# A change to a kernel

A Trainium2 kernel in raw Bass. Each change is traced through the code before it is run; then its result is given, and at the end why.

## The inputs

The reference program's inputs, by name, type and shape:

~~~text
x: float32 [2, 512, 128]
ctx_768: float32 [2, 32, 96]
L0_attn_W_attn: float32 [128, 384]
L0_attn_b_attn: float32 [384]
L0_attn_W_proj: float32 [128, 128]
L0_attn_b_proj: float32 [128]
L0_xattn_Wq: float32 [128, 1024]
L0_xattn_Wk: float32 [96, 1024]
L0_xattn_Wv: float32 [96, 1024]
L0_xattn_Wo: float32 [1024, 128]
L0_xattn_bo: float32 [128]
L0_ffn_router_w: float32 [8, 128]
L0_ffn_gate_w: float32 [8, 352, 128]
L0_ffn_up_w: float32 [8, 352, 128]
L0_ffn_down_w: float32 [8, 128, 352]
~~~

## The kernel

This version passes the check below. Parts that the changes do not touch are left out, as marked.

~~~python
from contextlib import ExitStack
import concourse.bass as bass
from concourse import mybir
F32 = mybir.dt.float32
BF16 = mybir.dt.bfloat16
I32 = mybir.dt.int32
ALU = mybir.AluOpType
ACT = mybir.ActivationFunctionType
AX = mybir.AxisListType
P = 128
B, T, D = 2, 512, 128
QT = T // P
NT = B * QT
H, DH = 16, 8
GH = 4
NG = B * H // GH
GPB = H // GH
SC = 9 * DH
MP = 2
SA = SC + MP
VW = 32
CT, CW = 32, 96
XH, XD = 16, 64
XC = XH * XD // P
XS = XH * CT
E, I = 8, 352
IC = 3
IR = I - 2 * P
PW = 2 * D + 1
RR = 32
STRIPS = P // RR
NU = (NT * P + E * (RR - 1)) // RR
NS = -(-NU // STRIPS)
READS = ((0, 1), (1, 3), (3, 6), (6, NS))
FILLS = 5
WARM_AGAIN = 3
WARM_LATER = 20
WARM = 12
YB = 4
EPS = 1e-5
LN3_LAG = 4
TA = 5
ROUND = float(1 << 23)
UNITS = 12
KU = 2 * QT
CONST_W = 3 * P + NS * STRIPS + E + NT
def max_units():
    units = []
    for qt in reversed(range(QT)):
        heads = {3: 1, 2: 1, 1: 2, 0: 2}[qt]
        units += [(qt, j, heads) for j in range(0, GH, heads)]
    return units
def decoder_layer(nc, x, ctx_t, w_attn, b_attn_qk, b_attn_v, w_proj, b_proj, wq_t, wk, wv, wo, bo,
                  router_t, gate_up, down, consts, out):
    units = max_units()
    assert len(units) == UNITS
    with ExitStack() as ctx:
        def sb(name, shape, dt=F32):
            return ctx.enter_context(nc.sbuf_tensor(name, shape, dt))
        def sem(name):
            return ctx.enter_context(nc.semaphore(name))
        q_parts_dram = nc.dram_tensor("q_parts_dram", (B, 3, DH, H, T), BF16, kind="Internal").ap()
        k_parts_dram = nc.dram_tensor("k_parts_dram", (B, 5, DH, H, T), BF16, kind="Internal").ap()
        routed_dram = nc.dram_tensor("routed_dram", (NS * P, PW), F32, kind="Internal").ap()
        cst = sb("cst", [P, CONST_W])
        ident = cst[:, 0:P]
        o0 = 3 * P
        unit_index = cst[:, o0:o0 + NS * STRIPS]
# ... lines 69 to 88 left out
        xn_t = sb("xn_t", [P, B, T])
        stat = sb("stat", [P, 3, NT, 6])
        mv = sb("mv", [P, 3, NT, 2])
        var_eps = sb("var_eps", [P, 2, NT])
# ... lines 93 to 129 left out
        a_sb = sb("a_sb", [P, B, XS])
        bm_sb = sb("bm_sb", [P, B, 4, D])
        attn_t = xn[:, 0:QT, :].rearrange("p t d -> p (t d)")
        xn2 = xn[:, QT:NT, :]
        xn2_t = xn_t
        xn3_t = sb("xn3_t", [P, P])
        x1 = sb("x1", [P, NT, D])
        xm = sb("xm", [P, 2, XH])
        xe = sb("xe", [P, 2, XS])
        xp = sb("xp", [P, 2, XS])
        xs_sum = sb("xs_sum", [P, 2, XH])
        xp_t = sb("xp_t", [P, 2, XS])
        row = sb("row", [P, NT, PW])
        xn3, x2 = row[:, :, 0:D], row[:, :, D:2 * D]
        row_token = row[:, :, 2 * D].bitcast(I32)
        logit_max = sb("logit_max", [P, NT])
# ... lines 146 to 153 left out
        shift = sb("shift", [P, E])
        beyond = sb("beyond", [P, NT - TA, E])
        slot_e = sb("slot_e", [P, NT, E])
        slot_f = sb("slot_f", [P, NT])
# ... lines 158 to 162 left out
        empty_row = sb("empty_row", [P, PW])
        routed_t = sb("routed_t", [P, 2, P])
        act_gate = sb("act_gate", [P, 2, I])
        hidden = sb("hidden", [P, 2, I])
        warm = sb("warm", [P, T], BF16)
        warm_act = sb("warm_act", [P, 1])
        ps = ctx.enter_context(nc.psum_tensor("ps", [P, 8, T], F32))
        names = """x0_in x1_in warm_ready ln1_sums w_attn_in bias_in const_in ctx_in wkv_in wqo_in proj_in xbias_in
            router_in experts_in const_ready ones_ready dve_chain pool_chain ln1_stats rstd1
            xn_ready xn_tr xn_t_ready qk_mm v_mm v_ready full_ready hi_ready rest_ready mid_ready
            low_ready parts_out0 parts_out1 stack0_first stack0_in stack1_first stack1_in ones_in
            kt_mm kt_read vt_mm vt_read kv_blk_zero a_mm a_read bm_mm bm_read unit_ready unit_read
            mparts_ready m_tr m_t_ready m_rows_even m_rows_odd st_ready exp_done masked pv_done
            o_copied o_tr attn_ready attn_tr attn_t_ready x1_mm x1_ready ln2_stats xn2_ready xn2_tr
            xn2_t_ready xs_mm ln2_sums ln3_sums xmax_ready xsum_ready xsub_ready xexp_done
            xinv_ready xp_ready xp_tr xp_t_ready x2_mm x2_ready ln3_stats xn3_ready xn3_tr
            xn3_t_ready logits_mm chosen_ready counts_mm slot_ready experts_known zero_ready
            zero_out scattered routed_in0 routed_in1 routed_in2 routed_in3 routed_tr routed_t_ready
            gate_mm up_mm silu_done hidden_ready hidden_tr hidden_t_ready y_mm y_ready out_done0
            out_done1 out_done2 out_done3 units_counted beyond_found old_slots beyond_chosen
            shift_known units_placed unit_batch_known bm_ready rstd2 rstd3 vg_ready xb_ready
            gate_up_copied down_copied last_down_copied""".split()
        s = {n: sem(n) for n in names}
        block = ctx.enter_context(nc.Block())
        def bank(n):
            return ps[:, n, :]
        def logits(lo, hi):
            return bank(5 if lo < TA else 1)[:, lo * E:hi * E]
        S_BANK = (0, 1)
        ST_BANK = (2, 4)
        O_BANK = 6
        MISC = 7
        PREP_BANK = (0, 6)
        def tile_offsets(engine, which, n, most):
            registers = [engine.alloc_register(f"offset{which}_{n}_{j}") for j in range(STRIPS)]
            engine.load(registers, unit_expert[0:1, which, STRIPS * n:STRIPS * (n + 1)])
            return [engine.snap(reg, donate=True, min_val=0, max_val=most) for reg in registers]
        @block.sync
        def _(sp):
            sp.dma_start(x_sb[:, 0:QT, :], x[0].rearrange("(t p) d -> p t d", p=P)).then_inc(s["x0_in"], 16)
            sp.dma_start(cst[:], consts).then_inc(s["const_in"], 16)
            sp.dma_start(w_attn_sb[:], w_attn).then_inc(s["w_attn_in"], 16)
            sp.dma_start(x_sb[:, QT:NT, :], x[1].rearrange("(t p) d -> p t d", p=P)).then_inc(s["x1_in"], 16)
            sp.dma_start(ctx_sb[:], ctx_t).then_inc(s["ctx_in"], 16)
            sp.dma_start(wk_sb, wk).then_inc(s["wkv_in"], 16)
            sp.dma_start(wv_sb, wv).then_inc(s["wkv_in"], 16)
            sp.dma_start(wq_sb, wq_t.rearrange("(c p) d -> p c d", p=P)).then_inc(s["wqo_in"], 16)
            sp.dma_start(wo_sb, wo.rearrange("(c p) d -> p c d", p=P)).then_inc(s["wqo_in"], 16)
            def max_rows(i):
                sp.wait_ge(s["m_t_ready"], i + 1)
                for c in range(MP):
                    sp.dma_start(qs[SC + c:SC + c + 1, GH * i:GH * (i + 1), :],
                                 m_t[GH * c:GH * (c + 1), :]).then_inc(s["m_rows_odd" if i % 2 else "m_rows_even"], 16)
            for b in range(B):
                out_sem = s[f"parts_out{b}"]
                for p, ready in enumerate(("hi_ready", "mid_ready", "low_ready")):
                    for w, dst in ((0, q_parts_dram), (1, k_parts_dram)):
                        sp.wait_ge(s[ready], 2 * b + w + 1)
                        if w == 1 and p < 2:
                            sp.dma_start(dst[b, p:p + 4:3].rearrange("c d h t -> (d h) c t"),
                                         part[:, w, p, b, :].unsqueeze(1).to_broadcast([P, 2, T])).then_inc(out_sem, 16)
                        else:
                            sp.dma_start(dst[b, p], part[:, w, p, b, :]).then_inc(out_sem, 16)
                sp.wait_ge(out_sem, 16 * 6)
# ... lines 227 to 254 left out
        def _(act):
            def copy(dst, src):
                return nc.scalar.activation(dst, src, ACT.Copy)
            act.dma_start(b_qk_sb[:], b_attn_qk).then_inc(s["bias_in"], 16)
            act.dma_start(b_v_sb[:], b_attn_v.partition_broadcast(P)).then_inc(s["bias_in"], 16)
            act.wait_ge(s["warm_ready"], 1)
            nc.scalar.activation(warm_act[:], warm[:, 0:1], ACT.Exp)
            def transposed(b):
                act.wait_ge(s["xn_tr"], b + 1)
                copy(xn_t[:, b, :], bank(b)).then_inc(s["xn_t_ready"], 1)
            def qk_parts(b):
                act.wait_ge(s["bias_in"], 32)
                for w in range(2):
                    n = 2 * b + w
                    act.wait_ge(s["qk_mm"], n + 1)
                    nc.scalar.activation(full[:, w, b, :], bank(2 + w), ACT.Identity,
                                         bias=b_qk_sb[:, w:w + 1]).then_inc(s["full_ready"], 1)
                    nc.scalar.activation(part[:, w, 0, b, :], bank(2 + w), ACT.Identity,
                                         bias=b_qk_sb[:, w:w + 1]).then_inc(s["hi_ready"], 1)
                for w in range(2):
                    act.wait_ge(s["rest_ready"], 2 * b + w + 1)
                    copy(part[:, w, 1, b, :], rest[:, w, b, :]).then_inc(s["mid_ready"], 1)
            def context(w, product, read, blk):
                act.wait_ge(s["kv_blk_zero"], 2)
                act.wait_ge(s[product], 1)
                for half in range(2):
                    rows = slice(64 * half, 64 * half + 64)
                    copy(blk[rows, :, :, half, :], ps[rows, 4 + w, :].rearrange("p (c b j) -> p c b j", c=XC, b=B))\
                        .then_inc(s[read], 1)
            transposed(0)
# ... lines 285 to 296 left out
            for n in range(2):
                act.wait_ge(s["a_mm"], n + 1)
                copy(a_sb[:, :, n * 256:(n + 1) * 256].rearrange("p b (c j) -> p b c j", c=4),
                     ps[:, 2 + n, :].rearrange("p (c b j) -> p b c j", c=4, b=B)).then_inc(s["a_read"], 1)
            def o_copy(i):
                act.wait_ge(s["pv_done"], QT * (i + 1))
                if i >= 1:
                    act.wait_ge(s["o_tr"], i)
                copy(o_sb[:, :], bank(O_BANK)).then_inc(s["o_copied"], 1)
            def m_copy(i):
                act.wait_ge(s["m_tr"], i + 1)
                if i >= 1:
                    act.wait_ge(s["m_rows_even" if i % 2 else "m_rows_odd"], 16 * MP * ((i - 1) // 2 + 1))
                copy(m_t[:, :], bank(MISC)[0:MP * GH, 0:T // 2].bitcast(BF16)).then_inc(s["m_t_ready"], 1)
            def exps(i, kt):
                for pair in range(2):
                    u = KU * i + 2 * kt + pair
                    act.wait_ge(s["st_ready"], u + 1)
                    if i >= 1:
                        act.wait_ge(s["pv_done"], QT * (i - 1) + kt + 1)
                    bk = ST_BANK[pair]
                    nc.scalar.activation(probs[:, kt, 2 * pair:2 * pair + 2, kt * P:T],
                                         ps[:, bk:bk + 2, kt * P:T], ACT.Exp,
                                         scale=float(DH) ** -0.5).then_inc(s["exp_done"], 1)
            m_copy(0)
            act.wait_ge(s["bm_mm"], 1)
            copy(bm_sb[:].rearrange("p b c d -> p (b c d)"),
                 ps[:, 4:6, :].rearrange("p a n -> p (a n)")).then_inc(s["bm_read"], 1)
            for i in range(NG):
                exps(i, 0)
                if i >= 1:
                    o_copy(i - 1)
                if i + 1 < NG:
                    m_copy(i + 1)
                for kt in range(1, QT):
                    exps(i, kt)
            o_copy(NG - 1)
            def norm3(t):
                act.wait_ge(s["rstd3"], t + 1)
                nc.scalar.activation(xn3[:, t, :], x2[:, t, :], ACT.Identity, scale=rstd3[:, t:t + 1],
                                     bias=shift3[:, t:t + 1]).then_inc(s["xn3_ready"], 1)
            def st_d(t):
                act.wait_ge(s["xsub_ready"], t + 1)
                nc.scalar.activation(xe[:, t % 2, :], xe[:, t % 2, :], ACT.Exp,
                                     scale=float(XD) ** -0.5).then_inc(s["xexp_done"], 1)
            def st_e(t):
                act.wait_ge(s["xp_tr"], t + 1)
                if t >= 2:
                    act.wait_ge(s["x2_mm"], t - 1)
                copy(xp_t[:, t % 2, :], bank(4)).then_inc(s["xp_t_ready"], 1)
            def st_f(t):
                act.wait_ge(s["xn3_tr"], t + 1)
                if t >= 1:
                    act.wait_ge(s["logits_mm"], t)
                copy(xn3_t[:], bank(2)[:, 0:P]).then_inc(s["xn3_t_ready"], 1)
            for step in range(2, NT + 5):
                late = step >= NT + 2
                for fn, lag in ((st_d, 2), (st_e, 3), (norm3, 5), (st_f, 5)) if late else \
                        ((st_d, 2), (norm3, 5), (st_e, 3), (st_f, 5)):
                    if 0 <= step - lag < NT:
                        fn(step - lag)
                if step == 2:
                    act.wait_ge(s["attn_tr"], 2)
                    act.wait_ge(s["x1_mm"], 1)
                    copy(attn_t[:], bank(PREP_BANK[1])).then_inc(s["attn_t_ready"], 1)
                if step == QT:
                    act.wait_ge(s["xn2_tr"], 2)
                    copy(xn2_t[:, 1, :], bank(PREP_BANK[1])).then_inc(s["xn2_t_ready"], 1)
            def mx_a(n):
                act.wait_ge(s["routed_tr"], n + 1)
                if n >= 2:
                    act.wait_ge(s["up_mm"], n - 1)
                copy(routed_t[:, n % 2, :], bank(0)[:, 0:P]).then_inc(s["routed_t_ready"], 1)
            def mx_b(n):
                act.wait_ge(s["gate_mm"], n + 1)
                if n >= 2:
                    act.wait_ge(s["hidden_ready"], n - 1)
                nc.scalar.activation(act_gate[:, n % 2, :], bank(1 + n % 2)[:, 0:I], ACT.Silu)\
                    .then_inc(s["silu_done"], 1)
            def mx_c(n):
                act.wait_ge(s["hidden_tr"], n + 1)
                if n >= 2:
                    act.wait_ge(s["y_mm"], n - 1)
                copy(hidden_t[:, n % 2, 0:2, :], bank(5)[:, 0:2 * P].rearrange("p (c q) -> p c q", c=2))
                copy(hidden_t[0:IR, n % 2, 2, :], bank(5)[0:IR, 2 * P:3 * P]).then_inc(s["hidden_t_ready"], 1)
            def copy_down(n):
                if n >= 2:
                    act.wait_ge(s["y_mm"], n - 1)
                offs = tile_offsets(act, 1, n, (E - 1) * IC * D)
                for j, off in list(enumerate(offs))[1:STRIPS - 1]:
                    copy(down_unit[:, n % 2, j - 1, :], down_sb[:, bass.ds(off, IC * D)])\
                        .then_inc(s["down_copied"], 1)
            nc.scalar.activation(warm_act[:], warm[:, 0:1], ACT.Silu)
# ... lines 390 to 393 left out
            for step in range(NS + 4):
                for fn, lag in ((mx_a, 0), (mx_b, 1), (mx_c, 2)):
                    if 0 <= step - lag < NS:
                        fn(step - lag)
                if 2 <= step - 2 < NS:
                    copy_down(step - 2)
        @block.gpsimd
        def _(pool):
# ... lines 402 to 408 left out
            def link(ins):
                chain[0] += 1
                ins.then_inc(s["pool_chain"], 1)
                pool.wait_ge(s["pool_chain"], chain[0])
            def inv_std(ln, b):
                pool.wait_ge(s[f"ln{ln + 1}_stats"], QT * (b + 1))
                tiles = slice(b * QT, (b + 1) * QT)
                link(nc.gpsimd.tensor_scalar(var_eps[:, ln, tiles], mv[:, ln, tiles, 1], EPS, None, ALU.add))
                nc.gpsimd.tensor_tensor(rstd[:, ln, tiles], var_eps[:, ln, tiles], neg_half[:, tiles], ALU.pow)\
                    .then_inc(s[f"rstd{ln + 1}"], 1)
# ... lines 419 to 426 left out
            pool.wait_ge(s["xbias_in"], 32)
            nc.gpsimd.tensor_tensor(xb[:], x_sb[:], b_proj_sb[:, :].unsqueeze(1).to_broadcast([P, NT, D]), ALU.add)\
                .then_inc(s["xb_ready"], 1)
            pool.wait_ge(s["bm_read"], 1)
            first_head = bm_sb[0:CT, :, 0, :]
            nc.gpsimd.tensor_tensor(first_head, first_head, bo_sb[0:CT, :].unsqueeze(1).to_broadcast([CT, B, D]),
                                    ALU.add).then_inc(s["bm_ready"], 1)
            pool.wait_ge(s["v_ready"], B)
            for i in range(NG):
# ... lines 436 to 449 left out
            def inv_std3(t):
                pool.wait_ge(s["ln3_stats"], t + 1)
                link(nc.gpsimd.tensor_scalar(var3[:, t:t + 1], mv[:, 2, t, 1:2], EPS, None, ALU.add))
                nc.gpsimd.tensor_scalar(neg_mean[:, t:t + 1], mv[:, 2, t, 0:1], -1.0, None, ALU.mult)
                link(nc.gpsimd.tensor_tensor(rstd3[:, t:t + 1], var3[:, t:t + 1], neg_half[:, 0:1], ALU.pow))
                nc.gpsimd.tensor_tensor(shift3[:, t:t + 1], neg_mean[:, t:t + 1], rstd3[:, t:t + 1], ALU.mult)\
                    .then_inc(s["rstd3"], 1)
            def probabilities(t):
                pool.wait_ge(s["xinv_ready"], t + 1)
                if t >= 2:
                    pool.wait_ge(s["xp_tr"], t - 1)
                nc.gpsimd.tensor_tensor(xp[:, t % 2, :].rearrange("p (h j) -> p h j", h=XH),
                                        xe[:, t % 2, :].rearrange("p (h j) -> p h j", h=XH),
                                        xs_sum[:, t % 2, :].unsqueeze(2).to_broadcast([P, XH, CT]), ALU.mult)\
                    .then_inc(s["xp_ready"], 1)
# ... lines 465 to 472 left out
            for t in range(NT):
                pool.wait_ge(s["xn3_ready"], t + 1)
                pool.wait_ge(s["x2_ready"], t + 1)
                pool.wait_ge(s["slot_ready"], 1 if t < TA else 2)
                nc.gpsimd.indirect_dma_start(routed_dram, bass.IndirectOffsetOnAxis(ap=slot[:, t:t + 1], axis=0),
                                             row[:, t, :], None).then_inc(s["scattered"], 16)
# ... lines 479 to 488 left out
        def _(dve):
            chain = [0]
            def link(ins):
                chain[0] += 1
                ins.then_inc(s["dve_chain"], 1)
                dve.wait_ge(s["dve_chain"], chain[0])
            v = nc.vector
            for b in range(B):
                dve.wait_ge(s[f"x{b}_in"], 16)
                for t in range(b * QT, (b + 1) * QT):
                    v.bn_stats(stat[:, 0, t, :], x_sb[:, t, :]).then_inc(s["ln1_sums"], 1)
                for t in range(b * QT, (b + 1) * QT):
                    dve.wait_ge(s["ln1_sums"], t + 1)
                    v.bn_aggr(mv[:, 0, t, :], stat[:, 0, t, :]).then_inc(s["ln1_stats"], 1)
                if b == 0:
                    v.memset(ones_bf[:], 1.0)
# ... lines 505 to 515 left out
            for b in range(B):
# ... lines 517 to 530 left out
                v.tensor_tensor(v_sb[:, b * QT:(b + 1) * QT, :, :].rearrange("p t h d -> p t (h d)"),
                                ps[:, 6 + b, :].rearrange("p (t n) -> p t n", t=QT),
                                b_v_sb[:, :].unsqueeze(1).to_broadcast([P, QT, D]), ALU.add)\
                    .then_inc(s["v_ready"], 1)
            def maxima(i, lo, hi):
                if lo == 0 and i >= 2:
                    dve.wait_ge(s["mparts_ready"], i - 1)
                for u in range(lo, hi):
                    qt, j, heads = units[u]
                    dve.wait_ge(s["unit_ready"], UNITS * i + u + 1)
                    w = (qt + 1) * P
                    v.tensor_reduce(mx[:, i % 2, qt, j:j + heads],
                                    bank(S_BANK[u % 2])[:, 0:heads * w].rearrange("p (h k) -> p h k", h=heads),
                                    AX.X, ALU.max).then_inc(s["unit_read"], 1)
            def max_parts(i):
                dve.wait_ge(s["unit_read"], UNITS * (i + 1))
                if i >= 1:
                    dve.wait_ge(s["m_tr"], i)
                hi, low = mparts[:, :, 0, :], mparts[:, :, 1, :]
                link(v.tensor_scalar(hi, mx[:, i % 2], -1.0, None, ALU.mult))
                v.scalar_tensor_tensor(out=low, in0=mx[:, i % 2], scalar=-1.0, in1=hi, op0=ALU.mult,
                                       op1=ALU.subtract).then_inc(s["mparts_ready"], 1)
            def attn_out(i):
                dve.wait_ge(s["o_tr"], i + 1)
                o = bank(MISC).rearrange("p (t h w) -> p t h w", t=QT, h=GH)
                link(v.reciprocal(den[:], o[:, :, :, DH]))
                b, g = i // GPB, i % GPB
                v.tensor_tensor(attn[:, b * QT:(b + 1) * QT, GH * g:GH * (g + 1), :], o[:, :, :, 0:DH],
                                den[:].unsqueeze(3).to_broadcast([P, QT, GH, DH]), ALU.mult)\
                    .then_inc(s["attn_ready"], 1)
# ... lines 561 to 563 left out
            def x1_add(b):
                dve.wait_ge(s["x1_mm"], b + 1)
                dve.wait_ge(s["xb_ready"], 1)
                tiles = slice(b * QT, (b + 1) * QT)
                v.tensor_tensor(x1[:, tiles, :], bank(PREP_BANK[b] + 1).rearrange("p (t d) -> p t d", t=QT),
                                xb[:, tiles, :], ALU.add).then_inc(s["x1_ready"], 1)
            def ln2_sums(b):
                dve.wait_ge(s["x1_ready"], b + 1)
                for t in range(b * QT, (b + 1) * QT):
                    v.bn_stats(stat[:, 1, t, :], x1[:, t, :]).then_inc(s["ln2_sums"], 1)
            def ln2_stats(b):
                for t in range(b * QT, (b + 1) * QT):
                    dve.wait_ge(s["ln2_sums"], t + 1)
                    v.bn_aggr(mv[:, 1, t, :], stat[:, 1, t, :]).then_inc(s["ln2_stats"], 1)
            def norm2(b):
                dve.wait_ge(s["rstd2"], b + 1)
                dve.wait_ge(s["ln2_stats"], QT * (b + 1))
                if b >= 1:
                    dve.wait_ge(s["xn2_tr"], b)
                for t in range(b * QT, (b + 1) * QT):
                    v.tensor_scalar(xn2[:, t % QT, :], x1[:, t, :], mv[:, 1, t, 0:1], rstd[:, 1, t:t + 1],
                                    ALU.subtract, ALU.mult).then_inc(s["xn2_ready"], 1)
            for i in range(NG):
# ... lines 587 to 596 left out
                if i + 2 < NG:
                    maxima(i + 2, 6, UNITS)
                    max_parts(i + 2)
                if i == NG - 2:
                    x1_add(0)
                    ln2_sums(0)
                    ln2_stats(0)
                    norm2(0)
            def heads(ap):
                return ap.rearrange("p (h j) -> p h j", h=XH)
            def over_keys(ap):
                return ap.unsqueeze(2).to_broadcast([P, XH, CT])
            def xmax(t):
                dve.wait_ge(s["xs_mm"], t + 1)
                v.tensor_reduce(xm[:, t % 2, :], heads(bank(t % 2)), AX.X, ALU.max).then_inc(s["xmax_ready"], 1)
            def xsub(t):
                dve.wait_ge(s["xmax_ready"], t + 1)
                if t >= 2:
                    dve.wait_ge(s["xp_ready"], t - 1)
                v.tensor_tensor(heads(xe[:, t % 2, :]), heads(bank(t % 2)), over_keys(xm[:, t % 2, :]),
                                ALU.subtract).then_inc(s["xsub_ready"], 1)
            def xsum(t):
                dve.wait_ge(s["xexp_done"], t + 1)
                v.tensor_reduce(xs_sum[:, t % 2, :], heads(xe[:, t % 2, :]), AX.X, ALU.add).then_inc(s["xsum_ready"], 1)
            def xinv(t):
                dve.wait_ge(s["xsum_ready"], t + 1)
                v.reciprocal(xs_sum[:, t % 2, :], xs_sum[:, t % 2, :]).then_inc(s["xinv_ready"], 1)
            def x2_add(t):
                dve.wait_ge(s["x2_mm"], t + 1)
                v.tensor_tensor(x2[:, t, :], bank(3)[:, 0:P], x1[:, t, :], ALU.add).then_inc(s["x2_ready"], 1)
            def ln3_sums(t):
                dve.wait_ge(s["x2_ready"], t + 1)
                v.bn_stats(stat[:, 2, t, :], x2[:, t, :]).then_inc(s["ln3_sums"], 1)
            def ln3_stats(t):
                dve.wait_ge(s["ln3_sums"], t + 1)
                v.bn_aggr(mv[:, 2, t, :], stat[:, 2, t, :]).then_inc(s["ln3_stats"], 1)
            xmax(0)
            xsub(0)
            attn_out(NG - 1)
            def step_work(step):
                for fn, lag in ((xsub, 2), (xmax, 1), (xsum, 2), (x2_add, 4), (xinv, 2), (ln3_sums, 4), (ln3_stats, 4)):
                    if 0 <= step - lag < NT and (step, fn) != (2, xsub):
                        fn(step - lag)
                    if (step, fn) == (3, xmax):
                        x1_add(1)
                        ln2_sums(1)
                        ln2_stats(1)
                    if (step, fn) == (4, xmax):
                        norm2(1)
            def choose(batch, lo, hi):
                dve.wait_ge(s["logits_mm"], hi)
                n = hi - lo
                lg = logits(lo, hi).rearrange("p (t e) -> p t e", t=n)
                link(v.tensor_reduce(logit_max[:, lo:hi], lg, AX.X, ALU.max))
                if n <= 2:
                    for t in range(lo, hi):
                        ranked = v.scalar_tensor_tensor(out=first[:, t], in0=lg[:, t - lo], scalar=logit_max[:, t:t + 1],
                                                        in1=first_rank, op0=ALU.is_equal, op1=ALU.mult)
                    link(ranked)
                else:
                    link(v.tensor_tensor(first[:, lo:hi], lg, logit_max[:, lo:hi].unsqueeze(2).to_broadcast([P, n, E]),
                                         ALU.is_equal))
                    link(v.tensor_tensor(first[:, lo:hi], first[:, lo:hi],
                                         first_rank.unsqueeze(1).to_broadcast([P, n, E]), ALU.mult))
                link(v.tensor_reduce(first_max[:, lo:hi], first[:, lo:hi], AX.X, ALU.max))
                v.tensor_tensor(chosen_bf[:, lo:hi], first[:, lo:hi],
                                first_max[:, lo:hi].unsqueeze(2).to_broadcast([P, n, E]), ALU.is_equal)\
                    .then_inc(s["chosen_ready"], 1)
            def counted(batch, n):
                c = bank(6 + batch)
                return c[:, 0:E], c[:, E:E + n * E].rearrange("p (t e) -> p t e", t=n)
            def over_t(ap, n):
                return ap.unsqueeze(1).to_broadcast([P, n, E])
            def slots_first():
                dve.wait_ge(s["counts_mm"], 1)
                dve.wait_ge(s["chosen_ready"], 1)
                count, rank = counted(0, TA)
                link(v.tensor_scalar(units_so_far[:, 0], count, (RR - 1) / (2.0 * RR), ROUND, ALU.add, ALU.add))
                link(v.tensor_scalar(units_new[:, 0], units_so_far[:, 0], ROUND, None, ALU.subtract))
                link(v.tensor_tensor_scan(units_end[:, 1:1 + E], units_new[:, 0], zeros_e[:], 0.0, ALU.add, ALU.add))
                start = units_end[:, 0:E]
                link(v.scalar_tensor_tensor(out=slot_e[:, 0:TA], in0=over_t(start, TA), scalar=float(RR), in1=rank,
                                            op0=ALU.mult, op1=ALU.add))
                link(v.tensor_tensor(slot_e[:, 0:TA], slot_e[:, 0:TA], chosen_bf[:, 0:TA], ALU.mult))
                link(v.tensor_reduce(slot_f[:, 0:TA], slot_e[:, 0:TA], AX.X, ALU.add))
                v.tensor_copy(slot[:, 0:TA], slot_f[:, 0:TA]).then_inc(s["slot_ready"], 1)
                link(v.tensor_tensor(old_end[:], start, units_new[:, 0], ALU.add))
            def slots_second():
                n = NT - TA
                dve.wait_ge(s["counts_mm"], 2)
                dve.wait_ge(s["chosen_ready"], 2)
                count, rank = counted(1, n)
                old_start, start = units_end[:, 0:E], units_end[:, E:2 * E]
                tiles = slice(TA, NT)
                v.tensor_scalar(units_so_far[:, 1], count, (RR - 1) / (2.0 * RR), ROUND, ALU.add, ALU.add)\
                    .then_inc(s["units_counted"], 1)
                v.scalar_tensor_tensor(out=beyond[:], in0=over_t(units_new[:, 0], n), scalar=float(RR), in1=rank,
# ... lines 694 to 696 left out
                v.tensor_tensor_scan(units_end[:, 1 + E:1 + 2 * E], units_new[:, 1], zeros_e[:], units_end[:, E:E + 1],
                                     ALU.add, ALU.add).then_inc(s["units_placed"], 1)
                v.scalar_tensor_tensor(out=slot_e[:, tiles], in0=over_t(old_start, n), scalar=float(RR), in1=rank,
                                       op0=ALU.mult, op1=ALU.add).then_inc(s["old_slots"], 1)
                dve.wait_ge(s["beyond_found"], 1)
                v.tensor_tensor(beyond[:], beyond[:], chosen_bf[:, tiles], ALU.mult).then_inc(s["beyond_chosen"], 1)
# ... lines 703 to 708 left out
                link(v.scalar_tensor_tensor(out=beyond[:], in0=beyond[:], scalar=float(RR), in1=over_t(shift[:], n),
                                            op0=ALU.mult, op1=ALU.mult))
                link(v.tensor_tensor(slot_e[:, tiles], slot_e[:, tiles], beyond[:], ALU.add))
                link(v.tensor_reduce(slot_f[:, tiles], slot_e[:, tiles], AX.X, ALU.add))
                v.tensor_copy(slot[:, tiles], slot_f[:, tiles]).then_inc(s["slot_ready"], 1)
            for step in range(2, NT + LN3_LAG):
# ... lines 715 to 734 left out
            def mx_b(n):
                dve.wait_ge(s["silu_done"], n + 1)
                dve.wait_ge(s["up_mm"], n + 1)
                if n >= 2:
                    dve.wait_ge(s["hidden_tr"], n - 1)
                v.tensor_tensor(hidden[:, n % 2, :], bank(3 + n % 2)[:, 0:I], act_gate[:, n % 2, :], ALU.mult)\
                    .then_inc(s["hidden_ready"], 1)
            def mx_d(n):
                dve.wait_ge(s["y_mm"], n + 1)
                for c, (n0, _) in enumerate(READS):
                    if n == n0:
                        dve.wait_ge(s[f"routed_in{c}"], 16)
                if n >= YB:
                    dve.wait_ge(s[f"out_done{n % YB}"], 16 * (n // YB))
                v.tensor_tensor(y_sb[:, n % YB, :], bank(6 + n % 2)[:, 0:D], routed[:, n, D:2 * D], ALU.add)\
                    .then_inc(s["y_ready"], 1)
            def copy_last_down(n):
                if n >= 2:
                    dve.wait_ge(s["y_mm"], n - 1)
                j = STRIPS - 1
                off = dve.value_load(unit_expert[0:1, 1, STRIPS * n + j:STRIPS * n + j + 1],
                                     min_val=0, max_val=(E - 1) * IC * D)
                v.tensor_copy(down_unit[:, n % 2, j - 1, :], down_sb[:, bass.ds(off, IC * D)])\
                    .then_inc(s["last_down_copied"], 1)
            def copy_gate_up(n):
                if n >= 2:
                    dve.wait_ge(s["up_mm"], n - 1)
                offs = tile_offsets(dve, 0, n, (E - 1) * 2 * I)
                for j, off in list(enumerate(offs))[1:]:
                    v.tensor_copy(gate_up_unit[:, n % 2, j - 1, :], gate_up_sb[:, bass.ds(off, 2 * I)])\
                        .then_inc(s["gate_up_copied"], 1)
# ... lines 766 to 780 left out
        def _(pe):
            def mm(o, lhs, rhs, start=True, stop=True):
                return nc.tensor.matmul(o, lhs, rhs, start=start, stop=stop)
            pe.wait_ge(s["warm_ready"], 1)
# ... lines 785 to 787 left out
            def transpose_input(b):
                for t in range(QT):
                    n = b * QT + t
                    pe.wait_ge(s["xn_ready"], n + 1)
                    last = nc.tensor.transpose(bank(b)[:, t * P:(t + 1) * P], xn[:, n, :], ident)
                last.then_inc(s["xn_tr"], 1)
            def qkv(b):
                pe.wait_ge(s["w_attn_in"], 16)
                pe.wait_ge(s["xn_t_ready"], b + 1)
                for w in range(2):
                    if b >= 1:
                        pe.wait_ge(s["hi_ready"], w + 1)
                    mm(bank(2 + w), w_attn_sb[:, w * D:(w + 1) * D], xn_t[:, b, :]).then_inc(s["qk_mm"], 1)
                for t in range(QT):
                    last = mm(bank(6 + b)[:, t * D:(t + 1) * D], xn_t[:, b, t * P:(t + 1) * P],
                              w_attn_sb[:, 2 * D:3 * D])
                last.then_inc(s["v_mm"], 1)
            def context(w, name, wt):
                for c in range(XC):
                    last = mm(bank(4 + w)[:, c * B * CT:(c + 1) * B * CT], wt[:, c * P:(c + 1) * P], ctx_sb[:])
                last.then_inc(s[name], 1)
# ... lines 809 to 818 left out
            def fold_a(c):
                if c == 0:
                    pe.wait_ge(s["wqo_in"], 32)
                    pe.wait_ge(s["kt_read"], 2)
                    pe.wait_ge(s["hi_ready"], 2 * B)
                last = mm(bank(2 + c // 4)[:, (c % 4) * P:(c % 4 + 1) * P], wq_sb[:, c, :],
                          k_blk[:, c].rearrange("p b h j -> p (b h j)"))
                if c % 4 == 3:
                    last.then_inc(s["a_mm"], 1)
            def fold_b(c):
                if c == 0:
                    pe.wait_ge(s["vt_read"], 2)
                rows = slice(64 * (c % 2), 64 * (c % 2) + 64)
                for b in range(B):
                    last = mm(ps[rows, 4 + b, (c // 2) * D:(c // 2 + 1) * D],
                              v_blk[:, c, b].rearrange("p h j -> p (h j)"), wo_sb[:, c, :])
                if c == XC - 1:
                    last.then_inc(s["bm_mm"], 1)
            def scores(i, lo, hi):
                for u in range(lo, hi):
                    qt, j0, heads = units[u]
# ... lines 840 to 849 left out
            def max_transposes(i):
                pe.wait_ge(s["mparts_ready"], i + 1)
                if i >= 3:
                    pe.wait_ge(s["attn_ready"], i - 2)
                for qt in range(QT):
                    last = nc.tensor.transpose(bank(MISC)[0:MP * GH, qt * P // 2:(qt + 1) * P // 2].bitcast(BF16),
                                               mparts[:, qt].rearrange("p c h -> p (c h)"), ident_bf)
                last.then_inc(s["m_tr"], 1)
            def scores_t(i, kt, pair):
                if kt == 0 and pair == 0:
                    pe.wait_ge(s["m_rows_odd" if i % 2 else "m_rows_even"], 16 * MP * (i // 2 + 1))
                u = KU * i + 2 * kt + pair
                if u >= 2:
# ... lines 863 to 870 left out
            def weighted(i, kt):
                pe.wait_ge(s["masked"], KU * i + 2 * kt + 2)
                pe.wait_ge(s["vg_ready"], QT * i + kt + 1)
                if kt == 0 and i >= 1:
                    pe.wait_ge(s["o_copied"], i)
                for j in range(GH):
                    last = mm(ps[VW * j:VW * (j + 1), O_BANK, kt * P:T], vg[:, kt, j, :], probs[:, kt, j, kt * P:T],
                              start=(kt == 0), stop=(kt == QT - 1))
                last.then_inc(s["pv_done"], 1)
            def o_transposes(i):
                pe.wait_ge(s["o_copied"], i + 1)
                pe.wait_ge(s["m_t_ready"], min(i + 3, NG))
                if i >= 1:
                    pe.wait_ge(s["attn_ready"], i)
                for qt in range(QT):
                    last = nc.tensor.transpose(bank(MISC)[:, qt * P:(qt + 1) * P], o_sb[:, qt * P:(qt + 1) * P], ident)
                last.then_inc(s["o_tr"], 1)
# ... lines 888 to 902 left out
            def attn_transposes(b):
                pe.wait_ge(s["attn_ready"], GPB * (b + 1))
                if b == 0:
                    pe.wait_ge(s["unit_read"], UNITS * NG)
                for t in range(QT):
                    last = nc.tensor.transpose(bank(PREP_BANK[b])[:, t * P:(t + 1) * P],
                                               attn[:, b * QT + t].rearrange("p h d -> p (h d)"), ident)
                last.then_inc(s["attn_tr"], 1)
            def project(b):
                pe.wait_ge(s["proj_in"], 16)
                pe.wait_ge(s["attn_t_ready"], b + 1)
                for t in range(QT):
                    last = mm(bank(PREP_BANK[b] + 1)[:, t * P:(t + 1) * P], attn_t[:, t * P:(t + 1) * P], w_proj_sb[:])
                last.then_inc(s["x1_mm"], 1)
            def xn2_transposes(b):
                for t in range(QT):
                    pe.wait_ge(s["xn2_ready"], b * QT + t + 1)
                    last = nc.tensor.transpose(bank(PREP_BANK[b])[:, t * P:(t + 1) * P], xn2[:, t, :], ident)
                last.then_inc(s["xn2_tr"], 1)
            def cross_scores(t):
                pe.wait_ge(s["xn2_t_ready"], t // QT + 1)
                if t >= 2:
                    pe.wait_ge(s["xsub_ready"], t - 1)
                mm(bank(t % 2), xn2_t[:, t // QT, (t % QT) * P:(t % QT + 1) * P], a_sb[:, t // QT, :])\
                    .then_inc(s["xs_mm"], 1)
            for i in range(NG):
# ... lines 929 to 942 left out
                    if kt == 0 and i + 1 < NG:
                        max_transposes(i + 1)
                    if kt == 1 and i >= 1:
                        o_transposes(i - 1)
                    if i + 2 < NG:
                        scores(i + 2, 3 * kt + 2, 3 * kt + 3)
                    if (i, kt) == (NG - 2, 0):
                        attn_transposes(0)
                    if (i, kt) == (NG - 2, 1):
                        project(0)
                    if (i, kt) == (NG - 1, 0):
                        xn2_transposes(0)
                    if (i, kt) == (NG - 1, 2):
                        cross_scores(0)
            cross_scores(1)
            weighted(NG - 1, QT - 1)
            o_transposes(NG - 1)
            attn_transposes(1)
            pe.wait_ge(s["exp_done"], KU * NG)
            def st_e(t):
                pe.wait_ge(s["xp_ready"], t + 1)
                if t >= 1:
                    pe.wait_ge(s["xp_t_ready"], t)
                for c in range(4):
                    last = nc.tensor.transpose(bank(4)[:, c * P:(c + 1) * P], xp[:, t % 2, c * P:(c + 1) * P], ident)
                last.then_inc(s["xp_tr"], 1)
            def st_e2(t):
                pe.wait_ge(s["xp_t_ready"], t + 1)
                if t == 0:
                    pe.wait_ge(s["bm_ready"], 1)
                if t >= 1:
                    pe.wait_ge(s["x2_ready"], t)
                for c in range(4):
                    last = mm(bank(3)[:, 0:D], xp_t[:, t % 2, c * P:(c + 1) * P], bm_sb[:, t // QT, c, :],
                              start=(c == 0), stop=(c == 3))
                last.then_inc(s["x2_mm"], 1)
            def st_f(t):
                pe.wait_ge(s["xn3_ready"], t + 1)
                if t >= 1:
                    pe.wait_ge(s["xn3_t_ready"], t)
                nc.tensor.transpose(bank(2)[:, 0:P], xn3[:, t, :], ident).then_inc(s["xn3_tr"], 1)
            def st_f2(t):
                pe.wait_ge(s["xn3_t_ready"], t + 1)
                if t == 0:
                    pe.wait_ge(s["router_in"], 16)
                if t == TA:
                    pe.wait_ge(s["xsub_ready"], NT)
                mm(logits(t, t + 1), xn3_t[:], router_sb[:]).then_inc(s["logits_mm"], 1)
            def counts(batch, lo, hi):
                o = bank(6 + batch)
                if batch == 0:
                    pe.wait_ge(s["xn2_t_ready"], B)
                    pe.wait_ge(s["x1_ready"], B)
                started = []
                def add(place, lhs, t, stop=False):
                    started.append(1)
                    return mm(o[:, place * E:(place + 1) * E], lhs, chosen_bf[:, t, :], start=len(started) == 1, stop=stop)
                for t in range(lo):
                    add(0, unit_share[:], t)
                    for k in range(hi - lo):
                        add(1 + k, ones_bf[:], t)
                pe.wait_ge(s["chosen_ready"], batch + 1)
                for t in range(lo, hi):
                    add(0, unit_share[:], t)
                for t in range(lo, hi):
                    for before in range(lo, t):
                        add(1 + t - lo, ones_bf[:], before)
                    last = add(1 + t - lo, before_bf, t, stop=t == hi - 1)
                last.then_inc(s["counts_mm"], 1)
            for step in range(2, NT + 5):
                late = step >= NT + 2
                for fn, lag in ((st_e, 3), (st_e2, 3), (st_f, 5), (st_f2, 5)) if late else \
                        ((st_e, 3), (cross_scores, 0), (st_f, 5), (st_e2, 3), (st_f2, 5)):
                    if 0 <= step - lag < NT and (step, fn) != (QT, cross_scores):
                        fn(step - lag)
                    if (step, fn) == (TA + 5, st_f2):
                        counts(0, 0, TA)
                    if (step, fn) == (2, cross_scores):
                        project(1)
                    if (step, fn) == (QT, st_e):
                        xn2_transposes(1)
                    if (step, fn) == (QT, st_e2):
                        cross_scores(QT)
            counts(1, TA, NT)
            pe.wait_ge(s["experts_in"], 32)
            pe.wait_ge(s["experts_known"], 2)
            first_gate_up = {}
            def find_gate_up(n):
                first_gate_up[n] = pe.value_load(unit_expert[0:1, 0, STRIPS * n:STRIPS * n + 1],
                                                 min_val=0, max_val=(E - 1) * 2 * I)
            find_gate_up(0)
            for _ in range(WARM_LATER):
                mm(bank(0), warm[:, 0:P], warm[:])
            def mx_a(n):
                for c, (n0, _) in enumerate(READS):
                    if n == n0:
                        pe.wait_ge(s[f"routed_in{c}"], 16)
                if n >= 1:
                    pe.wait_ge(s["routed_t_ready"], n)
                nc.tensor.transpose(bank(0)[:, 0:P], routed[:, n, 0:D], ident).then_inc(s["routed_tr"], 1)
            def mx_b(n):
                off = first_gate_up[n]
                pe.wait_ge(s["routed_t_ready"], n + 1)
                pe.wait_ge(s["gate_up_copied"], (STRIPS - 1) * (n + 1))
                for start, base, name, free in ((0, 1, "gate_mm", "silu_done"), (I, 3, "up_mm", "hidden_ready")):
                    if n >= 2:
                        pe.wait_ge(s[free], n - 1)
                    mm(bank(base + n % 2)[0:RR, 0:I], routed_t[:, n % 2, 0:RR], gate_up_sb[:, bass.ds(off + start, I)])
                    for j in range(1, STRIPS):
                        strip = slice(RR * j, RR * (j + 1))
                        last = mm(bank(base + n % 2)[strip, 0:I], routed_t[:, n % 2, strip],
                                  gate_up_unit[:, n % 2, j - 1, start:start + I])
                    last.then_inc(s[name], 1)
            def mx_c(n):
                pe.wait_ge(s["hidden_ready"], n + 1)
                if n >= 1:
                    pe.wait_ge(s["hidden_t_ready"], n)
                nc.tensor.transpose(bank(5)[:, 0:P], hidden[:, n % 2, 0:P], ident)
                nc.tensor.transpose(bank(5)[:, P:2 * P], hidden[:, n % 2, P:2 * P], ident)
                nc.tensor.transpose(bank(5)[0:IR, 2 * P:3 * P], hidden[:, n % 2, 2 * P:I], ident)\
                    .then_inc(s["hidden_tr"], 1)
            def mx_d(n):
# ... lines 1065 to 1071 left out
                for c, rows in enumerate((P, P, IR)):
                    ends = dict(start=(c == 0), stop=(c == IC - 1))
                    mm(bank(6 + n % 2)[0:RR, 0:D], hidden_t[0:rows, n % 2, c, 0:RR],
                       down_sb[0:rows, bass.ds(off + c * D, D)], **ends)
                    for j in range(1, STRIPS):
                        strip = slice(RR * j, RR * (j + 1))
                        last = mm(bank(6 + n % 2)[strip, 0:D], hidden_t[0:rows, n % 2, c, strip],
                                  down_unit[0:rows, n % 2, j - 1, c * D:(c + 1) * D], **ends)
                last.then_inc(s["y_mm"], 1)
            for step in range(NS + 3):
                if 1 <= step < NS:
                    find_gate_up(step)
                for fn, lag in ((mx_a, 0), (mx_b, 1), (mx_c, 2), (mx_d, 3)):
                    if 0 <= step - lag < NS:
                        fn(step - lag)
def kernel(**inputs):
    import numpy as _np
# ... lines 1089 to 1128 left out
    for name, v in arrays.items():
        v = _np.ascontiguousarray(v)
        feed[f"in_{name}"] = v
        args[name] = nc.dram_tensor(f"in_{name}", v.shape, _mybir.dt.from_np(v.dtype), kind="ExternalInput").ap()
    out = nc.dram_tensor("out_0", (B, T, D), F32, kind="ExternalOutput").ap()
# ... lines 1134 to 1137 left out
~~~

## The check

Each version is built for the chip and then run in the instruction-level simulator with its race detector on. The run must end, and the outputs must be finite and agree with the reference within bounds. A version can fail by a data race, a semaphore race, a deadlock, NaN or inf, wrong values, a read of memory that it has not written, or a refusal by the build. The simulator fills memory that was never written with NaN and refuses most reads of bytes that still belong to an earlier tile. The race detector takes semaphore waits and drains, with what follows from them, as order. Queue order serves between TensorE's matmuls and transposes, except in the row-tile case below; on another engine it does not order a compute instruction's write after an earlier compute instruction's read, whatever the distance. It also counts as data races, when nothing orders them, two engines on one PSUM bank and 32-partition quadrant, reads included; two matmuls from different row tiles of one tiling mode into one bank and quadrant; and two Pool instructions in which different Q7 cores both read or both write the same 16 partitions, the cores being counted from each operand's start partition. A wait on an engine's compute instruction covers its earlier compute instructions. Most reads of SBUF or PSUM bytes last written under another tensor's name are refused, padding included.

## Change 1, to the kernel above

~~~diff
--- before.py
+++ after.py
@@ -187,11 +187,13 @@
         def bank(n):
             return ps[:, n, :]
         def logits(lo, hi):
-            return bank(5 if lo < TA else 1)[:, lo * E:hi * E]
+            return bank(7 if lo < TA else 1)[:, lo * E:hi * E]
         S_BANK = (0, 1)
         ST_BANK = (2, 4)
         O_BANK = 6
         MISC = 7
+        def x2_ps(t):
+            return bank(5 if t % 2 else 3)[:, 0:P]
         PREP_BANK = (0, 6)
         def tile_offsets(engine, which, n, most):
             registers = [engine.alloc_register(f"offset{which}_{n}_{j}") for j in range(STRIPS)]
@@ -331,8 +333,12 @@
                 for kt in range(1, QT):
                     exps(i, kt)
             o_copy(NG - 1)
+            def x2_copy(t):
+                act.wait_ge(s["ln3_sums"], t + 1)
+                copy(x2[:, t, :], x2_ps(t)).then_inc(s["x2_ready"], 1)
             def norm3(t):
                 act.wait_ge(s["rstd3"], t + 1)
+                act.wait_ge(s["x2_ready"], t + 1)
                 nc.scalar.activation(xn3[:, t, :], x2[:, t, :], ACT.Identity, scale=rstd3[:, t:t + 1],
                                      bias=shift3[:, t:t + 1]).then_inc(s["xn3_ready"], 1)
             def st_d(t):
@@ -351,8 +357,8 @@
                 copy(xn3_t[:], bank(2)[:, 0:P]).then_inc(s["xn3_t_ready"], 1)
             for step in range(2, NT + 5):
                 late = step >= NT + 2
-                for fn, lag in ((st_d, 2), (st_e, 3), (norm3, 5), (st_f, 5)) if late else \
-                        ((st_d, 2), (norm3, 5), (st_e, 3), (st_f, 5)):
+                for fn, lag in ((st_d, 2), (st_e, 3), (x2_copy, 4), (norm3, 5), (st_f, 5)) if late else \
+                        ((st_d, 2), (x2_copy, 5), (norm3, 5), (st_e, 3), (st_f, 5)):
                     if 0 <= step - lag < NT:
                         fn(step - lag)
                 if step == 2:
@@ -621,12 +627,9 @@
             def xinv(t):
                 dve.wait_ge(s["xsum_ready"], t + 1)
                 v.reciprocal(xs_sum[:, t % 2, :], xs_sum[:, t % 2, :]).then_inc(s["xinv_ready"], 1)
-            def x2_add(t):
+            def ln3_sums(t):
                 dve.wait_ge(s["x2_mm"], t + 1)
-                v.tensor_tensor(x2[:, t, :], bank(3)[:, 0:P], x1[:, t, :], ALU.add).then_inc(s["x2_ready"], 1)
-            def ln3_sums(t):
-                dve.wait_ge(s["x2_ready"], t + 1)
-                v.bn_stats(stat[:, 2, t, :], x2[:, t, :]).then_inc(s["ln3_sums"], 1)
+                v.bn_stats(stat[:, 2, t, :], x2_ps(t)).then_inc(s["ln3_sums"], 1)
             def ln3_stats(t):
                 dve.wait_ge(s["ln3_sums"], t + 1)
                 v.bn_aggr(mv[:, 2, t, :], stat[:, 2, t, :]).then_inc(s["ln3_stats"], 1)
@@ -634,7 +637,7 @@
             xsub(0)
             attn_out(NG - 1)
             def step_work(step):
-                for fn, lag in ((xsub, 2), (xmax, 1), (xsum, 2), (x2_add, 4), (xinv, 2), (ln3_sums, 4), (ln3_stats, 4)):
+                for fn, lag in ((xsub, 2), (xmax, 1), (xsum, 2), (ln3_sums, 4), (xinv, 2), (ln3_stats, 4)):
                     if 0 <= step - lag < NT and (step, fn) != (2, xsub):
                         fn(step - lag)
                     if (step, fn) == (3, xmax):
@@ -967,14 +970,16 @@
                     last = nc.tensor.transpose(bank(4)[:, c * P:(c + 1) * P], xp[:, t % 2, c * P:(c + 1) * P], ident)
                 last.then_inc(s["xp_tr"], 1)
             def st_e2(t):
+                pe.wait_ge(s["x1_ready"], t // QT + 1)
+                if t >= 2:
+                    pe.wait_ge(s["x2_ready"], t - 1)
+                mm(x2_ps(t), ident, x1[:, t, :], start=True, stop=False)
                 pe.wait_ge(s["xp_t_ready"], t + 1)
                 if t == 0:
                     pe.wait_ge(s["bm_ready"], 1)
-                if t >= 1:
-                    pe.wait_ge(s["x2_ready"], t)
                 for c in range(4):
-                    last = mm(bank(3)[:, 0:D], xp_t[:, t % 2, c * P:(c + 1) * P], bm_sb[:, t // QT, c, :],
-                              start=(c == 0), stop=(c == 3))
+                    last = mm(x2_ps(t), xp_t[:, t % 2, c * P:(c + 1) * P], bm_sb[:, t // QT, c, :],
+                              start=False, stop=(c == 3))
                 last.then_inc(s["x2_mm"], 1)
             def st_f(t):
                 pe.wait_ge(s["xn3_ready"], t + 1)
@@ -985,6 +990,7 @@
                 pe.wait_ge(s["xn3_t_ready"], t + 1)
                 if t == 0:
                     pe.wait_ge(s["router_in"], 16)
+                    pe.wait_ge(s["x1_ready"], B)
                 if t == TA:
                     pe.wait_ge(s["xsub_ready"], NT)
                 mm(logits(t, t + 1), xn3_t[:], router_sb[:]).then_inc(s["logits_mm"], 1)
~~~

### Trace

1. Hunks in order.
 - `logits`: the first batch (t < TA = 5) moves from bank 5 to bank 7. `x2_ps(t)` is new: bank 3 for even t, bank 5 for odd t.
 - ACT gains `x2_copy(t)`, which waits on `ln3_sums`, copies PSUM to `x2[:, t]` and increments `x2_ready`. `norm3` gains a wait on `x2_ready`.
 - The ACT step lists gain `x2_copy`, with lag 5 normally and lag 4 when `late`.
 - DVE loses `x2_add`. `ln3_sums` reads PSUM directly, after `x2_mm`. The `step_work` list shrinks to match.
 - PE `st_e2` opens each group with an identity matmul of `x1` and waits on `x1_ready` and `x2_ready >= t-1`. The four products follow with `start=False`.
 - `st_f2(0)` waits for `x1_ready >= 2`.

2. Does bank 7 still hold live data when logits 0 is written? `project(1)` writes `PREP_BANK[1] + 1` = 7, and `x1_add(1)` reads it. The added `pe.wait_ge(s["x1_ready"], B)` requires both adds to be complete. `attn_out(7)` also reads bank 7, but `attn_transposes(1)` waits for `attn_ready` 8 before `project(1)`. This is closed by those waits.

3. `counts(1)` also writes bank 7 (`bank(6 + batch)`), and its first adds precede the wait for `chosen_ready` 2. Could it overwrite logits still being read? `counts(0)` earlier on PE waited for `chosen_ready >= 1`. That increment comes from the last instruction of the first `choose`, after linked steps that read `lg`. Logits 5 to 7 use bank 1, so nothing in bank 7 is needed by then. Closed by `pe.wait_ge(s["chosen_ready"], batch + 1)` in batch 0.

4. Are banks 3 and 5 free at the first `st_e2`? The score tiles used banks 2 to 5, and PE passes `pe.wait_ge(s["exp_done"], KU * NG)` before this loop. Later, bank 5 is used by `mx_c` and bank 3 by the up products. These follow the routed reads; the scatters themselves wait on `x2_ready`. No conflict appears from the printed lines.

5. Is the accumulation sound? The identity matmul has `start=True` and covers all 128 partitions and 128 columns. Four products follow in the same bank with no other write to it between them. The Trainium skill's PSUM page says a first matmul clears the bits and overwrites, and later ones add where the bits are set. The sum is therefore x1 plus the product. The operands are SBUF fp32 with a PSUM destination, which is legal. `x1[:, t]` is written before the `x1_ready` wait is met: value 1 for t = 0..3, value 2 for t = 4..7.

6. Does ACT meet DVE or PE in an x2 bank? `ln3_sums(t)` reads after `x2_mm >= t+1`, and `x2_copy(t)` reads after `ln3_sums >= t+1`. PE at t+2 needs `x2_ready >= t+1`. With one copy per t in order, this serialises the three engines. That premise must be tested against the loop.

7. The ACT loop runs `for step in range(2, NT + 5)`, so steps 2 to 12, with `late = step >= 10`. The `x2_copy` calls by hand:
 - step 5: lag 5, t = 0; step 6: t = 1; step 7: t = 2; step 8: t = 3; step 9: t = 4.
 - step 10: lag is now 4, t = 6.
 - step 11: t = 7. Step 12: t = 8, which is not below NT.
 The copy for t = 5 is never issued. The other functions keep the same lag in both lists: `st_d` 2, `st_e` 3, `norm3` 5 and `st_f` 5. Only `x2_copy` jumps.

8. Is there another writer of `x2[:, 5]` or another increment of `x2_ready`? The diff removes `x2_add`, which had both. The printed lines show only `x2_copy` now. The semaphore can reach 7: five from t = 0..4, and two from t = 6 and 7.

9. Early steps first. PE `st_e2(2)` at step 5 needs `x2_ready` 1, from copy(0). ACT issues copy(0) at step 5 before its `st_e(2)`, after DVE's `ln3_sums(0)` in step 4. A middle trip, `st_e2(5)` at step 8, needs 4 from copy(3) at ACT step 8. Neither trip waits on itself.

10. Step 10 on ACT: `st_e(7)`, then `x2_copy(6)` waits for `ln3_sums` 7. DVE's `ln3_sums(6)` needs `x2_mm` 7, and PE's `st_e2(6)` needs `x2_ready` 5, which copy(4) gave. If DVE reaches step 10's `ln3_sums(6)`, copy(6) raises the semaphore to 6. `norm3(5)` then passes its wait for 6 and reads `x2[:, 5]`, which no printed line writes. Those bytes would be NaN in the simulator. The DVE loop body that places `choose` and `slots_first` is left out, so whether DVE stalls sooner is not settled.

11. Step 10 on PE: `st_e2(7)` needs 6, which copy(6) supplied. Copy(7) then raises `x2_ready` to 7, and `norm3(6)` passes its wait for 7. Step 12: `norm3(7)` waits for 8. No increment remains, so ACT stops for ever. PE's `st_f(7)` waits for `xn3_ready` 8, and `st_f2(7)` and `counts(1)` behind it never run. Pool's scatter for t = 7 waits for `xn3_ready` 8 too. The run cannot end.

12. Ranking. The bank moves and the accumulation hold. The skipped t = 5 has two consequences: a NaN-filled read at `norm3(5)`, and a wait for 8 on a semaphore that tops out at 7. The shortage is certain on every schedule and stops the run before any output can be judged. The NaN read may be reported sooner if the simulator checks at the instruction, so it stays the strong alternative. The forecast is a hang.

Verdict before the run: it deadlocks (chance of passing: 2 in 100).

### Result

The version read memory that it had not written, or went out of bounds.

~~~text
RuntimeError: Attempt to read data for sbuf tensor row (id: 55) accessed memory that's uninitialized
~~~

## Trying a fix

Steps 7 and 10 found this fault: `(x2_copy, 4)` in the `late` list skips t = 5, so `norm3(5)` reads unwritten `x2[:, 5, :]`. `x2` is a view of `row`, the tensor named; its id 55 is only a label.

~~~diff
--- before.py
+++ after.py
@@ -358,5 +358,5 @@
             for step in range(2, NT + 5):
                 late = step >= NT + 2
-                for fn, lag in ((st_d, 2), (st_e, 3), (x2_copy, 4), (norm3, 5), (st_f, 5)) if late else \
+                for fn, lag in ((st_d, 2), (st_e, 3), (x2_copy, 5), (norm3, 5), (st_f, 5)) if late else \
                         ((st_d, 2), (x2_copy, 5), (norm3, 5), (st_e, 3), (st_f, 5)):
                     if 0 <= step - lag < NT:
~~~

With lag 5 in both lists, steps 10, 11 and 12 copy t = 5, 6 and 7, so `x2_ready` reaches 8 and each `norm3(t)` follows its own copy. `st_e2(7)` needs 6, from copy(5), which needs only `ln3_sums` 6 and `st_e2(5)`; no circle appears. The left-out DVE loop and a second fault hidden by the early stop remain small risks. Chance of passing: 90 in 100.

The patched version passed the check.

The pass confirms that lag 5 in both lists closes the skip, and the left-out DVE loop the forecast left open did not stall the run; the patched version was not run on a chip. It cures the fault without adding a wait. It gives up the earlier place the `late` list meant for the last copies: `x2_copy(6)` and `x2_copy(7)` now come one step later. The printed lists show no other lag that changes. The try's "needs only" left out one link: on ACT's queue `x2_copy(5)` also stands behind `st_e(7)`, which waits for `xp_tr` 8. PE's `st_e(7)` gives that before `st_e2(7)`, so no circle comes from it.

## Why change 1 failed

The check's rule decides the case: a version can fail by a read of memory that it has not written, and `norm3(5)` makes such a read. The counting wait in `norm3` could not prevent it, because a count cannot tell which tile was copied. Before the change, `x2_add` kept lag 4 in a single list, so no tile could be skipped.

A chip would be harmed too, by the code: tile 5 would be normalised from leftover bytes, and `norm3(7)` would then wait for 8 on a semaphore that ends at 7 (not run).

The trace in hindsight. The forecast was wrong. Steps 7 and 10 reached the real cause, including `norm3(5)` passing on 6; step 12 misranked it. It put the hang first as certain on every schedule. But the stop it describes is `norm3(7)` at ACT step 12, and ACT issues `norm3(5)` at step 10, ahead of it on the same in-order queue. For that shortage to stop ACT, the unwritten read must already have run. The check states that unwritten memory is NaN and that such a read fails, and the loop `for step in range(2, NT + 5)` shows the order.

The wait that step 11 names for Pool's scatter at t = 7 stands in the code, but in that hang Pool would not get so far. The scatters are issued in order, and t = 5 already waits for `slot_ready` 2. `slots_second` gives that only after `counts_mm` 2, which comes from `counts(1)`, and step 11 itself has `counts(1)` never run (not run).

The hang put first is absent from the patched version: eight copies raise `x2_ready` to 8.

To carry over. Where a step loop picks between two lists of functions with lags, list the tile each function gets on both sides of the switch: a lag that drops by one skips a tile, and a counting wait can still pass on the next tile's increment. When one skip causes both an unwritten read and a semaphore shortage, place both on the engine's queue before ranking them.
